# A change to a kernel

A Trainium2 kernel in raw Bass. Each change is traced through the code before it is run; then its result is given, and at the end why.

## The inputs

The reference program's inputs, by name, type and shape:

~~~text
x: float32 [8, 112, 256]
ctx_1024: float32 [8, 375, 256]
g_xattn: float32 [2]
g_ffn: float32 [2]
L0_xattn_Wq: float32 [256, 256]
L0_xattn_Wkv: float32 [256, 512]
L0_xattn_Wp: float32 [256, 256]
L0_xattn_bp: float32 [256]
L0_xattn_ln_g: float32 [16]
L0_xattn_ln_b: float32 [16]
L0_ffn_weight: float32 [256, 256]
L0_ffn_aux_weight1: float32 [256, 256]
L0_ffn_aux_weight2: float32 [256, 256]
L0_ffn_bias: float32 [256]
L1_xattn_Wq1: float32 [256, 512]
L1_xattn_Wk1: float32 [256, 512]
L1_xattn_Wv1: float32 [256, 512]
L1_xattn_Wk2: float32 [256, 512]
L1_xattn_Wv2: float32 [256, 512]
L1_xattn_Wo: float32 [512, 256]
L1_xattn_bo: float32 [256]
L1_ffn_gate_w: float32 [8, 256]
L1_ffn_gate_up_proj: float32 [8, 2048, 256]
L1_ffn_down_proj: float32 [8, 256, 1024]
~~~

## The kernel

This version passes the check below. Parts that the changes do not touch are left out, as marked.

~~~python
import itertools
import numpy as np
import concourse.bass as bass
from concourse import mybir
from contextlib import ExitStack
F = mybir.dt.float32
FR = mybir.dt.float32r
I32 = mybir.dt.int32
U32 = mybir.dt.uint32
ALU = mybir.AluOpType
ACT = mybir.ActivationFunctionType
AX = mybir.AxisListType
NB, NQ, NC, D = 8, 112, 375, 256
H0, H1 = 16, 8
NT = NB * NQ
NE, NI = 8, 1024
KT1 = [(0, 112), (112, 125), (237, 125), (362, 125)]
EPS = 1e-5
NO_ROW = 4096
ROW = D + 2
class Order:
    def __init__(self):
        self.entries, self.ordinal, self.total = [], {}, {}
    def put(self, stage, *i):
        self.total[stage] = self.total.get(stage, 0) + 1
        self.ordinal[(stage, *i)] = self.total[stage]
        self.entries.append((stage, *i))
    def n(self, stage, *i):
        return self.ordinal[(stage, *i)]
class Engine:
    def __init__(self, eng):
        self.eng, self.met = eng, [{}]
    def wait_ge(self, sem, value):
        if self.met[-1].get(sem.name, 0) < value:
            self.eng.wait_ge(sem, value)
            self.met[-1][sem.name] = value
def matmul3(e, out, a, b, start, stop):
    (ah, al), (bh, bl) = a, b
    e.matmul(out, ah, bh, start=start, stop=False)
    e.matmul(out, ah, bl, start=False, stop=False)
    return e.matmul(out, al, bh, start=False, stop=stop)
def f_(ap):
    return ap.bitcast(F)
NPAIR = NB * H1 // 2
LAST_A = 2 * NB - 1
SPLIT_FROM = 2
PAIRED = [(n, f) for n in range(NB, 2 * NB) for f in range(H1 // 2)]
NQUAD = NB * H0 // 4
BANK_USERS = ("xt", "kp", "v", "spk", "spq", "qt2", "ff0", "ff1", "ff2", "k1", "q1", "v1", "obT", "awT", "wo", "f2",
              "rt0", "rt4", "rb")
def emptied_by(stage, *i):
    other = {"rb": "rbc", "obT": "aw", "awT": "aT", "rt0": "rt1", "rt4": "rt5"}
    if stage in ("wo", "f2"):
        return "res", i[0] % NB, 2 if stage == "f2" else 1 if i[0] < NB else 3
    if stage in ("kp", "v"):
        return {"kp": "kq", "v": "vc"}[stage], i[0], i[1]
    return (other.get(stage, stage + "c"), *i)
QUAD = ((-0.75, "S0"), (0.52, "max0"), (3.51, "qt2"), (3.89, "qt2c"), (7.55, "st"), (8.59, "ex"), (10.69, "V0"))
FIRST = ((-30, "stats0", 0), (-29.76, "rs0", 0), (-29, "wq"), (-24.69, "norm", 0, 0), (-25, "gain"),
# ... lines 60 to 69 left out
PREP = ((-37.87, "cs"), (-35.37, "norm", 0), (-32.44, "kp", 1, 0), (-32.74, "xt", 0), (-30.56, "xtc", 0),
# ... lines 71 to 74 left out
VALUES = ((-14.52, "v", 1, 0), (-13.63, "vc", 1), (-0.32, "v", 0, 0), (2.34, "v", 0, 1), (6.34, "vc", 0))
# ... lines 76 to 79 left out
PAIR = ((0.31, "S"), (3.2, "sc"), (9.69, "T"), (13.33, "V"))
PAIR_LAST = ((-1.33, "S"), (4.41, "T"), (9.45, "V"))
# ... lines 82 to 92 left out
TAIL_LAST = ((1.58, "rv"), (4.84, "rb"), (6.92, "rbc"), (8.1, "aT"), (9.72, "wo"), (10.67, "res", 3),
             (12.58, "stats", 3), (13.49, "norm", 3), (14.22, "xt", 3), (14.48, "xtc", 3), (18.76, "rt0"),
             (18.07, "rt1"), (18.88, "rt2"), (19.96, "rt3"), (22.21, "rt4"), (24.61, "rt5"))
SPLIT = ((4.0, 0), (4.72, 1), (6.9, 2), (15.65, 3), (15.74, 4), (22.13, 5))
WARM = {("kp", 0, 1, 0): 36, ("spk", 0, 0): 26, ("spk", 0, 2): 24, ("xt", NB - 1, 3): 18, ("rt4", NB - 1): 26, ("xin", 0): 56}
def attention_order():
    order, timed = Order(), []
    TQ, TP, TL = 5.5, 6.4, 4.4
    T1 = TQ * NQUAD + 4
    def at(time, *entry):
        timed.append((time, len(timed), entry))
# ... lines 104 to 137 left out
def expert_order():
# ... lines 139 to 146 left out
    for c in range(3):
        put("load", 2, c)
    put("xin", 0)
    units = [(x, dc) for x in range(NE) for dc in range(4)]
    for i in range(len(units) + 2):
        if i < len(units):
# ... lines 153 to 156 left out
            if dc == 2 and x + 1 < NE:
                put("xin", x + 1)
                if x + 2 < NE:
                    put("pair", x + 2)
# ... lines 161 to 183 left out
def build(nc, A, out):
    ctx = ExitStack()
    with ctx:
        def sb(name, shape, dt=F):
            return ctx.enter_context(nc.sbuf_tensor(name, shape, dt))
        sems = {}
        def s(name):
            if name not in sems:
                sems[name] = ctx.enter_context(nc.semaphore("s_" + name))
            return sems[name]
        def overlay(size, *groups):
            made = {}
            for group in groups:
                with ExitStack() as own:
                    for name, n, dt in group:
                        made[name] = own.enter_context(nc.sbuf_tensor(name, [128, n], dt))
            sb(groups[0][0][0] + "_all", [128, size])
            return made
        ps = ctx.enter_context(nc.psum_tensor("ps", [128, 8, 512], F))
        ident = sb("ident", [128, 128])
        X = sb("X", [NQ, NB, D])
        XN = sb("XN", [NQ, NB, ROW])
# ... lines 206 to 213 left out
        B = overlay(30720,
# ... lines 215 to 224 left out
        def tile(name, *shape):
            a = B[name][0:shape[0], :]
            if len(shape) == 3:
                a = a.rearrange("p (a b) -> p a b", a=shape[1])
            if len(shape) == 4:
                a = a.rearrange("p (a b c) -> p a b c", a=shape[1], b=shape[2])
            return a
        CT, ZT = tile("CT", 128, 2, 3000), tile("ZT", 128, 4 * ROW)
        KT = [tile(f"KT{i}", 128, 4, 376) for i in range(2)]
        QA, QB = ([tile(f"{n}{i}", 128, 448) for i in range(2)] for n in ("QA", "QB"))
        KN = [tile(f"KN{i}", 125, 4, 512) for i in range(2)]
        kraw = tile("kraw", 125, 2, 512)
        V0 = [tile(f"V0{i}", 125, 3, 512) for i in range(2)]
        KK = [tile(f"KK{i}", 128, 8, 488) for i in range(2)]
        QL = [tile(f"QL{i}", 128, 2, 4, NQ) for i in range(2)]
        VV = [tile(f"VV{i}", 125, 4, 512) for i in range(2)]
        W1 = {n: tile(n, 128, 2, 512) for n in w1n}
        WO = tile("WO", 128, 4, 256)
        WR, WL = [B[f"WR{i}"] for i in range(3)], [B[f"WL{i}"] for i in range(3)]
        WH = [B[f"WH{i}"] for i in range(2)]
        WS, XGf = overlay(3584, [("WS", 3584, F)], [("XGf", 3584, FR)]).values()
        XTf, XTo = overlay(1792, [("XT", 1792, F)], [("XTo", 1536, FR)]).values()
        XT = XTf[:, :].rearrange("p (a b) -> p a b", a=2)
        def cols(o, a, b):
            return WS[:, o:o + a * b].rearrange("p (a b) -> p a b", a=a)
        Wq0, Wkv, Wp = cols(0, 2, 256), cols(512, 2, 512), cols(1536, 2, 256)
        FW = [cols(2048 + 512 * i, 2, 256) for i in range(3)]
        GW = sb("GW", [128, 2, NE])
        bias = sb("bias", [NQ, 3, D])
        PF = sb("P", [128, 5120])
        P = PF[0:NQ, 0:2048].rearrange("p (a b) -> p a b", a=4)
        PT = PF[:, 2048:4736].rearrange("p (a b) -> p a b", a=6)
        PQ = PF[0:125, 1088:5120].rearrange("p (a b) -> p a b", a=3)
# ... lines 258 to 268 left out
        FT, FC = (S2[:, o:o + 512].rearrange("p (a b) -> p a b", a=2) for o in (2048, 2560))
        tt = sb("tt", [NQ, 2, D])
        G, Bt = (S2[0:NQ, i * 256:(i + 1) * 256] for i in range(2))
        CS = [tile(f"CS{i}", 128, 2, 2, 376) for i in range(2)]
# ... lines 273 to 275 left out
        R = {n: sb("r_" + n, [NQ, NB, NE]) for n in ("p", "e1", "o1", "e2", "o2", "p2", "m", "t", "u")}
# ... lines 277 to 284 left out
        tri, ones = sq[0:NQ, 0, 0:NQ], sq[0:NQ, 1, 0:NQ]
        XN2s = [(t[0:NQ, 0:k * ROW].rearrange("p (a b) -> p a b", a=k), k) for t, k in
                ((B["XN2a"], 5), (B["XN2b"], 1), (S2[:, 3072:4096], 2))]
        XN2 = [t[:, i, :] for t, k in XN2s for i in range(k)]
        EX = sb("EX", [128, NE, 3, 2])
        rows_i = sb("rows_i", [128, NE, 3], I32)
        xs = nc.dram_tensor("xs", [NE * NT, ROW], F).ap()
        result = out.rearrange("b q d -> (b q) d")
        def weight(x, t_):
            return EX[:, x, t_, 0:1]
        def result_rows(x, t_):
            return bass.IndirectOffsetOnAxis(ap=rows_i[:, x, t_:t_ + 1], axis=0)
        def scatter_add(e, rows, src):
            return e.indirect_dma_start(result, rows, src, None, bounds_check=NT - 1, oob_is_err=False, compute_op=ALU.add)
        PTf = PF[:, 1536:5120]
        HS = PTf[:, 0:1024]
        SG, H32 = (PTf[:, o:o + 1024].rearrange("p (a b) -> p a b", a=2) for o in (1024, 2048))
        HT = HTf[:, 0:3072].rearrange("p (j v n) -> p j v n", j=3, v=2)
        HTo = (HTf[:, 3072:4096], XTo[:, 0:1024])
        XGT = XGf[:, 0:2048].rearrange("p (j v n) -> p j v n", j=2, v=2)
        XGTo = XTo[:, 1024:1536].rearrange("p (v n) -> p v n", v=2)
        YSo = PTf[:, 3072:3328]
        YS = cols(2048, 4, 256)
        XG = PF[:, 0:1280].rearrange("p (a b) -> p a b", a=5)
# ... lines 309 to 318 left out
        def bank(*entry):
            return 5 + bank_use[entry][0]
        def bank_sem(*entry):
            return s(f"bank{bank_use[entry][0]}")
        def emptied(*entries):
            values = {}
            for entry in entries:
                k, n = bank_use[entry]
                values[k] = max(values.get(k, 0), n)
            return [(s(f"bank{k}"), v) for k, v in values.items()]
        PAIRS = [(0, 1), (2, 3), (4, 7)]
        pair_use = {}
        for entry in moe.entries:
            if entry[0] in ("xin", "up"):
                pair_use[entry] = len(pair_use)
        def pair_done(*entry):
            u = pair_use[entry]
            return s(f"pair{u % 3}"), u // 3 + 1
        def pair(n, f):
            return (n - NB) * (H1 // 2) + f
        def scores_of(n):
            return pair(n, H1 // 2)
        def first_layer_left(w, b):
            w.wait_ge(s("st"), 4 * (NB - 1 + b))
            w.wait_ge(s("av0"), 4 * (NB - 1 + b))
        def split_done(x, c):
            return s("wl"), 6 * x + c + 1
        ONES_SET, PS_SET, ZT_SET, KV_SET, Q_SET, G_SET = 2, 6, 6, 12, 18, 20
        ID_SET, MH_SET, V0_SET, KN1_SET, PAD_SET = 2, 3, 8, 10, 12
        def heads(tile_):
            return tile_.rearrange("p (h d) -> p h d", d=32)
        def keep_warm(e, w, *entry):
            w.wait_ge(s("pool0"), ID_SET)
            for _ in range(WARM.get(entry, 0)):
                e.transpose(ps[:, 0, 0:128], ident[:, :], ident[:, :])
        def context0(e, to, b, j, cs):
            off = j * 125
            for k in range(2):
                if b < SPLIT_FROM:
                    t = e.matmul(to, CT[:, k, b * NC + off:b * NC + off + 125], Wkv[:, k, cs], start=(k == 0),
                                 stop=(k == 1))
                else:
                    t = matmul3(e, to, [CS[b % 2][:, v, k, off:off + 125] for v in range(2)],
                                [W_[:, k, cs] for W_ in Wkvs], k == 0, k == 1)
            return t
        def tensor_attention(e, w):
            def take(*entry):
                k, n = bank_use[entry]
                if n > 1:
                    w.wait_ge(s(f"bank{k}"), n - 1)
                return 5 + k
# ... lines 370 to 648 left out
                elif stage == "rt0":
                    b, = i
                    bk = take(stage, b)
                    w.wait_ge(s("in_GW"), 16)
                    for sem_, v in emptied(("xt", b, 3)):
                        w.wait_ge(sem_, v)
                    for k in range(2):
                        t = e.matmul(ps[0:NQ, bk, 0:8], XT[:, k, b * NQ:(b + 1) * NQ], GW[:, k, :],
                                     start=(k == 0), stop=(k == 1))
                    t.then_inc(s("rt0"), 1)
                elif stage == "rt4":
                    b, = i
                    bk = take(stage, b)
                    w.wait_ge(s("rconst"), 7)
                    w.wait_ge(s("rchain"), 24 * b + 13)
                    e.matmul(ps[0:NQ, bk, 0:8], tri[:, :], R["m"][:, b, :], start=True, stop=True)
                    t = e.matmul(ps[0:NQ, bk, 8:16], ones[:, :], R["m"][:, b, :], start=True, stop=True)
                    t.then_inc(s("rt4"), 1)
        def tensor_experts(e, w):
            w.wait_ge(s("prob"), 2 * NPAIR)
            w.wait_ge(s("pt_act"), NPAIR)
            w.wait_ge(s("pt_dve"), NPAIR)
            w.wait_ge(s("aT1"), NB)
            for sem_, v in emptied(*bank_use):
                w.wait_ge(sem_, v)
            count = []
            for stage, *i in moe.entries:
                keep_warm(e, w, stage, *i)
                if stage == "xin":
                    x, = i
                    u, j = pair_use[(stage, x)], x % 2
                    bk = PAIRS[u % 3][0]
                    if u >= 3:
                        w.wait_ge(s(f"pair{u % 3}"), u // 3)
                    for t_ in range(2):
                        w.wait_ge(s(f"xg{2 * j + t_}"), 32 * (x // 2 + 1))
                        for k in range(2):
                            t = e.transpose(ps[:, bk, k * 256 + t_ * 128:k * 256 + t_ * 128 + 128],
                                            XG[:, 2 * j + t_, k * 128:(k + 1) * 128], ident[:, :])
                    t.then_inc(s("xin"), 1)
                elif stage == "up":
                    x, dc = i
                    if dc == 2:
                        count.append(count_of(e, w, x))
                    u, j = pair_use[(stage, x, dc)], x % 2
                    if u >= 3:
                        w.wait_ge(s(f"pair{u % 3}"), u // 3)
                    w.wait_ge(*pair_done("xin", x))
                    for part in range(2):
                        for c2 in range(2):
                            for k in range(2):
                                o = k * 2048 + part * 1024 + (2 * dc + c2) * 128
                                w.wait_ge(*split_done(x, o // 1024))
                                t = matmul3(e, ps[:, PAIRS[u % 3][part], c2 * 256:(c2 + 1) * 256],
                                            [WH[x % 2][:, o:o + 128], WL[x % 3][:, o:o + 128]],
                                            [XGT[:, j, v, k * 256:(k + 1) * 256] for v in range(2)], k == 0, k == 1)
                        t.then_inc(s("gate" if part == 0 else "up"), 1)
                elif stage == "down":
                    x, dc = i
                    u = 4 * x + dc
                    w.wait_ge(s("hid"), u + 1)
                    w.wait_ge(*split_done(x, 4 + dc // 2))
                    for t_ in range(2):
                        if dc == 0 and x > 0:
                            w.wait_ge(s(f"yc{t_}"), x)
                        for c2 in range(2):
                            o, wo = c2 * 256 + t_ * 128, 4096 + (2 * dc + c2) * 256
                            t = matmul3(e, ps[:, 5 + t_, 0:256], [HT[:, u % 3, v, o:o + 128] for v in range(2)],
                                        [WH[x % 2][:, wo:wo + 256], WL[x % 3][:, wo:wo + 256]],
                                        dc == 0 and c2 == 0, dc == 3 and c2 == 1)
                        t.then_inc(s("down"), 1)
                elif stage == "over":
                    x, = i
                    with e.If(count[x] > 256):
                        w.met.append(dict(w.met[-1]))
                        pairs_out(w, x)
                        w.wait_ge(s("yc0"), x + 1)
                        w.wait_ge(s("yc1"), x + 1)
                        w.wait_ge(s("xg4"), 32 * (x + 1))
                        tensor_tile(e, w, (WH[x % 2], WL[x % 3]), x)
                        w.met.pop()
                    skipped(e, s("tile_pe"), 6 * x, 6)
                elif stage == "far":
                    count.append(count_of(e, w, NE))
                    with e.If(count[NE] > 384):
                        w.met.append(dict(w.met[-1]))
                        for x in range(NE):
                            with e.If(count[x] > 384):
                                w.met.append(dict(w.met[-1]))
                                pairs_out(w, NE - 1)
                                w.wait_ge(s("yc0"), NE)
                                w.wait_ge(s("yc1"), NE)
                                w.wait_ge(s("far_wl"), 6 * (x + 1))
                                for k in range(4):
                                    w.wait_ge(s("far_x"), 32 * (4 * x + k + 1))
                                    tensor_tile(e, w, (WH[0], WL[0]), NE + 4 * x + k)
                                w.met.pop()
                            skipped(e, s("tile_pe"), 6 * (NE + 4 * x), 24)
                        w.met.pop()
        def counts(e, w):
            return [count_of(e, w, x) for x in range(NE + 1)]
        def count_of(e, w, x):
            w.wait_ge(s("cnt"), 1)
            return e.value_load(cnt[0:1, x:x + 1], min_val=0, max_val=NT)
        def pairs_out(w, x):
            before = [pair_use[q] for q in moe.entries[:moe.entries.index(("over", x))] if q in pair_use]
            for k in range(3):
                w.wait_ge(s(f"pair{k}"), 1 + max(u // 3 for u in before if u % 3 == k))
        def sent_before(w, x, k):
            if k:
                w.wait_ge(s(f"far_y{x}"), 16 * k)
            else:
                w.wait_ge(s("tile_y"), 16 * NE)
                w.wait_ge(s("far_done"), x)
        def skipped(e, sem, before, by):
            with e.Else():
                if before:
                    e.wait_ge(sem, before)
                e.sem_inc(sem, by)
        def tensor_tile(e, w, W, k):
            pe, act, dve = s("tile_pe"), s("tile_act"), s("tile_dve")
            for c in range(2):
                t = e.transpose(ps[:, 5, c * 128:(c + 1) * 128], XG[:, 4, c * 128:(c + 1) * 128], ident[:, :])
            t.then_inc(pe, 1)
            w.wait_ge(dve, 5 * k + 1)
            for q in range(2):
                for part in range(2):
                    for z in range(2):
                        o = z * 2048 + part * 1024 + q * 512
                        t = matmul3(e, ps[:, 2 * q + part, :], [XGTo[:, v, z * 128:(z + 1) * 128] for v in range(2)],
                                    [W_[:, o:o + 512] for W_ in W], z == 0, z == 1)
                t.then_inc(pe, 1)
            for q, bk in ((0, 4), (1, 7)):
                w.wait_ge(dve, 5 * k + 2 + q)
                for c in range(4):
                    t = e.transpose(ps[:, bk, c * 128:(c + 1) * 128], HS[:, (4 * q + c) * 128:(4 * q + c + 1) * 128],
                                    ident[:, :])
                t.then_inc(pe, 1)
            for c in range(8):
                w.wait_ge(dve, 5 * k + 4 + c // 4)
                t = matmul3(e, ps[:, 6, 0:256], [HTo[v][:, c * 128:(c + 1) * 128] for v in range(2)],
                            [W_[:, 4096 + c * 256:4352 + c * 256] for W_ in W], c == 0, c == 7)
            t.then_inc(pe, 1)
            w.wait_ge(act, 6 * k + 6)
        def vector_start(e, w):
            e.memset(KN[0], 0.0).then_inc(s("dve0"), 1)
            w.wait_ge(s("dve0"), 1)
            e.memset(KN[0][:, 0:3, :].rearrange("p t (h d) -> p (t h) d", d=32)[:, :, 16:17], 1.0).then_inc(s("dve0"), 1)
            e.memset(ps[:, 5:8, :], 0.0).then_inc(s("dve0"), 1)
            e.memset(ZT, 0.0).then_inc(s("dve0"), 1)
            e.memset(ps[:, 2:4, :], 0.0).then_inc(s("dve0"), 1)
            w.wait_ge(s("dve0"), 4)
            e.memset(ZT.rearrange("p (a b) -> p a b", b=ROW)[:, :, D + 1:ROW], float(NO_ROW)).then_inc(s("dve0"), 1)
            centre_weights(e, w, Wkv, "in_Wkv", PS_SET)
        def centre_weights(e, w, W, what, at):
            w.wait_ge(s(what), 16)
            for k in range(2):
                h = W[:, k, 0:256].rearrange("p (h d) -> p h d", d=16)
                e.tensor_reduce(S2[:, 960:976], h, AX.X, ALU.add).then_inc(s("dve0"), 1)
                w.wait_ge(s("dve0"), at + 1)
                e.tensor_scalar(S2[:, 976:992], S2[:, 960:976], 1.0 / 16, None, ALU.mult).then_inc(s("dve0"), 1)
                w.wait_ge(s("dve0"), at + 2)
                e.tensor_tensor(h, h, S2[:, 976:992].unsqueeze(2).to_broadcast([128, 16, 16]),
                                ALU.subtract).then_inc(s("dve0"), 1)
                at += 3
            w.wait_ge(s("dve0"), at)
# ... lines 815 to 970 left out
        def context_split(stage, b):
            return b - SPLIT_FROM + 1 if stage == "cs" else NB - SPLIT_FROM + b + 1
        def weights_split(stage, k):
            if stage == "wkv":
                cs = slice(256 * k, 256 * k + 256)
                return Wkv[:, :, cs], Wkvs[0][:, :, cs], Wkvs[1][:, :, cs], k + 1
            return W1["Wv2" if k else "Wk2"], *W2s[k], k + 3
        radd_order = [(x[1], x[2] if x[0] == "res" else 2) for x in order.entries
                      if x[0] == "radd" or x[0] == "res" and x[2] != 2]
        def radd_value(b, r):
            return radd_order.index((b, r)) + 1
        def keys_copy(e, w, b, j):
            w.wait_ge(s("spk"), o_("spk", b, j))
            if b >= 2:
                w.wait_ge(s("sc0"), 4 * (b - 1))
                w.wait_ge(s("st"), 4 * (b - 1))
            dst = KT[b % 2][:, :, j * 125:(j + 1) * 125]
            src = ps[:, bank("spk", b, j), 0:500].rearrange("p (g n) -> p g n", g=4)
            if j == 2:
                t = e.activation(dst, src, ACT.Copy)
            else:
                t = e.tensor_copy(dst, src)
            t.then_inc(bank_sem("spk", b, j), 1)
# ... lines 994 to 1059 left out
        def first_of(e, w, at, src, v, eq, mx, oh):
            w.wait_ge(s("rchain"), at)
            e.tensor_reduce(v, src, AX.X, ALU.max).then_inc(s("rchain"), 1)
            w.wait_ge(s("rchain"), at + 1)
            e.scalar_tensor_tensor(eq, src, v, dec[:, :], ALU.is_equal, ALU.mult).then_inc(s("rchain"), 1)
            w.wait_ge(s("rchain"), at + 2)
            e.tensor_reduce(mx, eq, AX.X, ALU.max).then_inc(s("rchain"), 1)
            w.wait_ge(s("rchain"), at + 3)
            e.tensor_scalar(oh, eq, mx, None, ALU.is_equal).then_inc(s("rchain"), 1)
        def vector_experts(e, w):
            w.wait_ge(s("rt4"), NB)
            for sem_, v in emptied(("rt4", NB - 1)):
                w.wait_ge(sem_, v)
            e.tensor_tensor(R["t"][:, 0, :], base_[:, 0, :], ebase[:, :], ALU.subtract).then_inc(s("cnt0"), 1)
            w.wait_ge(s("cnt0"), 1)
            e.tensor_copy(cnt[:, 0:NE], R["t"][:, 0, :]).then_inc(s("cnt0"), 1)
            e.tensor_reduce(r1["d"][:, 0:1], R["t"][:, 0, :], AX.X, ALU.max).then_inc(s("cnt0"), 1)
            w.wait_ge(s("cnt0"), 3)
            e.tensor_copy(cnt[:, NE:NE + 1], r1["d"][:, 0:1]).then_inc(s("cnt"), 1)
            count = counts(e, w)
            for stage, *i in moe.entries:
                if stage == "split":
                    split_low(e, w, *i)
                elif stage == "xin":
                    x, = i
                    u, j = pair_use[(stage, x)], x % 2
                    w.wait_ge(s("xina"), x + 1)
                    e.tensor_tensor(XGT[:, j, 1, :], ps[:, PAIRS[u % 3][0], :], f_(XGT[:, j, 0, :]),
                                    ALU.subtract).then_inc(s(f"pair{u % 3}"), 1)
                elif stage == "up":
                    x, dc = i
                    u, n = pair_use[(stage, x, dc)], 4 * x + dc
                    w.wait_ge(s("up"), n + 1)
                    w.wait_ge(s("silu"), n + 1)
                    e.tensor_tensor(H32[:, n % 2, :], SG[:, n % 2, :], ps[:, PAIRS[u % 3][1], :],
                                    ALU.mult).then_inc(s(f"pair{u % 3}"), 1)
                elif stage == "hid":
                    x, n = i[0], 4 * i[0] + i[1]
                    w.wait_ge(s("hhi"), n + 1)
                    e.tensor_tensor(HT[:, n % 3, 1, :], H32[:, n % 2, :], f_(HT[:, n % 3, 0, :]),
                                    ALU.subtract).then_inc(s("hid"), 1)
                elif stage == "down" and i[1] == 3:
                    x, k = i[0], 2 * (i[0] % 2)
                    w.wait_ge(s("down"), 2 * (4 * x + 3) + 1)
                    if x >= 2:
                        w.wait_ge(s(f"y{k}"), 16 * (x // 2))
                    e.tensor_scalar(YS[:, k, :], ps[:, 5, 0:256], weight(x, 0), None, ALU.mult).then_inc(s("yc0"), 1)
                    if x == NE - 1:
                        w.wait_ge(s("down"), 8 * NE)
                        w.wait_ge(s(f"y{k + 1}"), 16 * (x // 2))
                        e.tensor_scalar(YS[:, k + 1, :], ps[:, 6, 0:256], weight(x, 1), None,
                                        ALU.mult).then_inc(s("yc1"), 1)
                elif stage == "over":
                    x, = i
                    with e.If(count[x] > 256):
                        w.met.append(dict(w.met[-1]))
                        vector_tile(e, w, x)
                        w.met.pop()
                    skipped(e, s("tile_dve"), 5 * x, 5)
                elif stage == "far":
                    with e.If(count[NE] > 384):
                        w.met.append(dict(w.met[-1]))
                        for x in range(NE):
                            with e.If(count[x] > 384):
                                w.met.append(dict(w.met[-1]))
                                for c in range(6):
                                    cs = slice(c * 1024, (c + 1) * 1024)
                                    w.wait_ge(s("far_wh"), 6 * x + c + 1)
                                    e.tensor_tensor(WL[0][:, cs], WR[0][:, cs], f_(WH[0][:, cs]),
                                                    ALU.subtract).then_inc(s("far_wl"), 1)
                                for k in range(4):
                                    vector_tile(e, w, NE + 4 * x + k)
                                w.met.pop()
                            with e.Else():
                                e.wait_ge(s("tile_dve"), 5 * (NE + 4 * x))
                                e.sem_inc(s("tile_dve"), 20)
                                if x:
                                    e.wait_ge(s("far_wl"), 6 * x)
                                e.sem_inc(s("far_wl"), 6)
                        w.met.pop()
        def vector_tile(e, w, k):
            pe, act, dve = s("tile_pe"), s("tile_act"), s("tile_dve")
            w.wait_ge(act, 6 * k + 1)
            e.tensor_tensor(XGTo[:, 1, :], ps[:, 5, 0:256], f_(XGTo[:, 0, :]), ALU.subtract).then_inc(dve, 1)
            for q in range(2):
                w.wait_ge(pe, 6 * k + 2 + q)
                w.wait_ge(act, 6 * k + 2 + q)
                e.tensor_tensor(HS[:, q * 512:(q + 1) * 512], SG[:, q, :], ps[:, 2 * q + 1, :], ALU.mult).then_inc(dve, 1)
            for q, bk in ((0, 4), (1, 7)):
                o = slice(q * 512, (q + 1) * 512)
                w.wait_ge(act, 6 * k + 4 + q)
                e.tensor_tensor(HTo[1][:, o], ps[:, bk, :], f_(HTo[0][:, o]), ALU.subtract).then_inc(dve, 1)
        def split_low(e, w, x, c):
            cs = slice(c * 1024, (c + 1) * 1024)
            w.wait_ge(s("wh"), 6 * x + c + 1)
            e.tensor_tensor(WL[x % 3][:, cs], WR[x % 3][:, cs], f_(WH[x % 2][:, cs]),
                            ALU.subtract).then_inc(s("wl"), 1)
        def scalar_start(e, w):
            e.dma_start(CT[:, :, 0:375], A["ctxT"].rearrange("(k p) n -> p k n", p=128)[:, :, 0:375]).then_inc(s("in_ct0"), 16)
            e.dma_start(Wq0[:, :, :], A["L0_xattn_Wq"].rearrange("(k p) n -> p k n", p=128)).then_inc(s("in_Wq"), 16)
            e.dma_start(G, A["lng16"].partition_broadcast(NQ)).then_inc(s("in_g"), 16)
            e.dma_start(Bt, A["lnb16"].partition_broadcast(NQ)).then_inc(s("in_bt"), 16)
            e.dma_start(gt[:, 0:2], A["g_xattn"].partition_broadcast(128)).then_inc(s("in_gx"), 16)
            e.dma_start(gt[:, 2:4], A["g_ffn"].partition_broadcast(128)).then_inc(s("in_gf"), 16)
            w.wait_ge(s("in_gx"), 16)
            w.wait_ge(s("in_gf"), 16)
            e.activation(tg[:, :], gt[:, :], ACT.Tanh).then_inc(s("act0"), 1)
# ... lines 1167 to 1328 left out
        def scalar_experts(e, w):
            w.wait_ge(s("rstd"), 2 * order.total["stats"])
            w.wait_ge(s("norm"), order.total["norm"])
            e.activation(ve[:, 0:1], mhalf[0:NQ, 0:1], ACT.Silu)
            w.wait_ge(s("rt4"), NB)
            count = counts(e, w)
            for stage, *i in moe.entries:
                if stage == "split":
                    if i == [1, 0]:
                        w.wait_ge(s("scores"), scores_of(2 * NB - 1))
                        w.wait_ge(s("av"), scores_of(2 * NB - 1))
                    split_high(e, w, *i)
                elif stage == "xin":
                    x, = i
                    w.wait_ge(s("xin"), x + 1)
                    e.activation(XGT[:, x % 2, 0, :], ps[:, PAIRS[pair_use[(stage, x)] % 3][0], :],
                                 ACT.Copy).then_inc(s("xina"), 1)
                elif stage == "up":
                    x, dc = i
                    n = 4 * x + dc
                    w.wait_ge(s("gate"), n + 1)
                    if n >= 2:
                        w.wait_ge(s("hid"), n - 1)
                    e.activation(SG[:, n % 2, :], ps[:, PAIRS[pair_use[(stage, x, dc)] % 3][0], :],
                                 ACT.Silu).then_inc(s("silu"), 1)
                elif stage == "hid":
                    n = 4 * i[0] + i[1]
                    w.wait_ge(*pair_done("up", *i))
                    if n >= 3:
                        w.wait_ge(s("down"), 2 * (n - 2))
                    e.activation(HT[:, n % 3, 0, :], H32[:, n % 2, :], ACT.Copy).then_inc(s("hhi"), 1)
                elif stage == "down" and i[1] == 3 and i[0] < NE - 1:
                    x, k = i[0], 2 * (i[0] % 2) + 1
                    w.wait_ge(s("down"), 2 * (4 * x + 3) + 2)
                    if x >= 2:
                        w.wait_ge(s(f"y{k}"), 16 * (x // 2))
                    e.activation(YS[:, k, :], ps[:, 6, 0:256], ACT.Copy, scale=weight(x, 1)).then_inc(s("yc1"), 1)
                elif stage == "over":
                    x, = i
                    with e.If(count[x] > 256):
                        w.met.append(dict(w.met[-1]))
                        pairs_out(w, x)
                        if x:
                            w.wait_ge(s("tile_y"), 16 * x)
                        scalar_tile(e, w, x, x)
                        w.met.pop()
                    skipped(e, s("tile_act"), 6 * x, 6)
                elif stage == "far":
                    with e.If(count[NE] > 384):
                        w.met.append(dict(w.met[-1]))
                        for x in range(NE):
                            with e.If(count[x] > 384):
                                w.met.append(dict(w.met[-1]))
                                pairs_out(w, NE - 1)
                                w.wait_ge(s("far_w"), 48 * (x + 1))
                                for c in range(6):
                                    cs = slice(c * 1024, (c + 1) * 1024)
                                    e.activation(WH[0][:, cs], WR[0][:, cs], ACT.Copy).then_inc(s("far_wh"), 1)
                                for k in range(4):
                                    sent_before(w, x, k)
                                    scalar_tile(e, w, NE + 4 * x + k, x)
                                w.met.pop()
                            with e.Else():
                                e.wait_ge(s("tile_act"), 6 * (NE + 4 * x))
                                e.sem_inc(s("tile_act"), 24)
                                if x:
                                    e.wait_ge(s("far_wh"), 6 * x)
                                e.sem_inc(s("far_wh"), 6)
                        w.met.pop()
        def scalar_tile(e, w, k, x):
            pe, act = s("tile_pe"), s("tile_act")
            w.wait_ge(pe, 6 * k + 1)
            e.activation(XGTo[:, 0, :], ps[:, 5, 0:256], ACT.Copy).then_inc(act, 1)
            for q in range(2):
                w.wait_ge(pe, 6 * k + 2 + q)
                e.activation(SG[:, q, :], ps[:, 2 * q, :], ACT.Silu).then_inc(act, 1)
            for q, bk in ((0, 4), (1, 7)):
                w.wait_ge(pe, 6 * k + 4 + q)
                e.activation(HTo[0][:, q * 512:(q + 1) * 512], ps[:, bk, :], ACT.Copy).then_inc(act, 1)
            w.wait_ge(pe, 6 * k + 6)
            e.activation(YSo, ps[:, 6, 0:256], ACT.Copy, scale=weight(x, 2)).then_inc(act, 1)
        def split_high(e, w, x, c):
            cs = slice(c * 1024, (c + 1) * 1024)
            w.wait_ge(s(f"wg{x % 3}{c // 2}"), 16 * (x // 3 + 1))
            if x >= 2:
                w.wait_ge(s("down"), 8 * (x - 1))
            e.activation(WH[x % 2][:, cs], WR[x % 3][:, cs], ACT.Copy).then_inc(s("wh"), 1)
        def pool_start(e, w):
            e.memset(ident[:, :], 0.0).then_inc(s("pool0"), 1)
            w.wait_ge(s("pool0"), 1)
            e.affine_select(out=ident[:, :], in_=ident[:, :], compare_op=ALU.not_equal, fill=1.0, base=0,
                            pattern=[[-1, 128]], channel_multiplier=1).then_inc(s("pool0"), 1)
            e.memset(mhalf[:, :], -0.5).then_inc(s("pool0"), 1)
            e.memset(YSo, 0.0).then_inc(s("pool0"), 1)
            for k in range(2):
                e.memset(V0[k], 0.0).then_inc(s("pool0"), 1)
                w.wait_ge(s("pool0"), 5 + 2 * k)
                e.memset(V0[k].rearrange("p b (h d) -> p (b h) d", d=32)[:, :, 16:17], 1.0).then_inc(s("pool0"), 1)
            e.memset(KN[1], 0.0).then_inc(s("pool0"), 1)
            w.wait_ge(s("pool0"), 9)
            e.memset(KN[1][:, 0:3, :].rearrange("p t (h d) -> p (t h) d", d=32)[:, :, 16:17], 1.0).then_inc(s("pool0"), 1)
            for k in range(2):
                e.tensor_copy(CS[k][:, :, :, NC:NC + 1], mhalf[:, 0:4].rearrange("p (v k n) -> p v k n", v=2, k=2)).then_inc(
                    s("pool0"), 1)
        def pool_attention(e, w):
            for stage, *i in order.entries:
                if stage == "rs0":
                    bs = slice(1, NB) if i[0] else slice(0, 1)
                    w.wait_ge(s("stats0"), 2 * bs.stop)
                    e.tensor_scalar(ve[:, bs], mv[:, bs, 1], EPS, None, ALU.add).then_inc(s("rstd0"), 1)
                    w.wait_ge(s("rstd0"), 2 * i[0] + 1)
                    e.tensor_tensor(rstd[:, bs], ve[:, bs], mhalf[0:NQ, bs], ALU.pow).then_inc(s("rstd0"), 1)
                elif stage == "stats":
                    b, r = i
                    k = 2 * o_("stats", b, r)
                    w.wait_ge(s("stats"), k)
# ... lines 1445 to 1468 left out
                elif stage == "rconst":
                    e.iota(ebi[:, 0, :], pattern=[[NT, NE]], base=0, channel_multiplier=0).then_inc(s("rconst"), 1)
                    e.iota(ebi[:, 1, :], pattern=[[-1, NE]], base=NE, channel_multiplier=0).then_inc(s("rconst"), 1)
                    w.wait_ge(s("rconst"), 1)
                    e.tensor_copy(ebase[:, :], ebi[:, 0, :]).then_inc(s("rconst"), 1)
                    w.wait_ge(s("rconst"), 2)
                    e.tensor_copy(dec[:, :], ebi[:, 1, :]).then_inc(s("rconst"), 1)
                    w.wait_ge(s("rconst"), 3)
                    e.tensor_copy(base_[:, 0, :], ebase[:, :]).then_inc(s("rconst"), 1)
                    w.wait_ge(s("ksc"), order.total["ksc"])
                    e.memset(ones[:, :], 1.0).then_inc(s("rconst"), 1)
                    w.wait_ge(s("rconst"), 6)
                    e.affine_select(out=tri[:, :], in_=ones[:, :], compare_op=ALU.is_ge, fill=0.0, base=-1,
                                    pattern=[[1, NQ]], channel_multiplier=-1).then_inc(s("rconst"), 1)
                    w.wait_ge(s("av0"), NQUAD)
                    w.wait_ge(s("kp"), order.total["kq"])
                    w.wait_ge(s("v"), order.total["vc"])
                    e.iota(token_i[:, :], pattern=[[NQ, NB]], base=0, channel_multiplier=1).then_inc(s("rconst"), 1)
                    w.wait_ge(s("rconst"), 8)
                    e.tensor_copy(XN[:, :, D + 1:ROW], token_i[:, :].unsqueeze(2)).then_inc(s("rconst"), 1)
                    b = 0
                    for to, n in XN2s:
                        e.tensor_copy(to[:, :, D + 1:ROW], token_i[:, b:b + n].unsqueeze(2)).then_inc(s("rconst"), 1)
                        b += n
                elif stage == "sc":
                    p = pair(*i)
                    w.wait_ge(s("rinv"), p + 1)
                    for z in range(2):
                        k = 2 * (p % 2) + z
                        e.tensor_scalar(P[:, k, 0:487], P[:, k, 0:487], rinv[:, k:k + 1], None,
                                        ALU.mult).then_inc(s("psc"), 1)
                elif stage == "rt5":
                    b, = i
                    w.wait_ge(s("norm"), o_("norm", b, 3))
                    w.wait_ge(s("zero"), 16 * 14)
                    w.wait_ge(s("xn2"), b + 1)
                    for z, (i_, rows) in enumerate(((i1, XN[:, b, :]), (i2, XN2[b]))):
                        w.wait_ge(s("rchain"), 24 * b + 21 + 3 * z)
                        e.indirect_dma_start(xs, bass.IndirectOffsetOnAxis(ap=i_[:, b:b + 1], axis=0), rows,
                                             None).then_inc(s("scatter"), 16)
        def rows_of(e, w, x):
            for k in (2 * (x % 2), 2 * (x % 2) + 1):
                w.wait_ge(s(f"xg{k}"), 32 * (x // 2 + 1))
            w.wait_ge(s("xg4"), 32 * (x + 1))
            e.tensor_copy(rows_i[:, x, :], EX[:, x, :, 1]).then_inc(s("rows"), 1)
            w.wait_ge(s("rows"), x + 1)
        def added(w, x):
            w.wait_ge(s("base"), 16 * NB)
            if x >= 0:
                for t_ in range(2):
                    w.wait_ge(s(f"y{2 * (x % 2) + t_}"), 16 * (x // 2 + 1))
                w.wait_ge(s("tile_y"), 16 * (x + 1))
        def pool_experts(e, w):
            for stage, *i in moe.entries:
                if stage == "rows":
                    rows_of(e, w, *i)
                elif stage == "sent":
                    x, = i
                    added(w, x - 1)
                    for t_ in range(2):
                        k = 2 * (x % 2) + t_
                        w.wait_ge(s(f"yc{t_}"), x + 1)
                        scatter_add(e, result_rows(x, t_), YS[:, k, :]).then_inc(s(f"y{k}"), 16)
                elif stage == "oversent":
                    x, = i
                    added(w, x - 1)
                    w.wait_ge(s("tile_act"), 6 * (x + 1))
                    scatter_add(e, result_rows(x, 2), YSo).then_inc(s("tile_y"), 16)
                    if x == 0:
                        most = count_of(e, w, NE)
                elif stage == "far":
                    with e.If(most > 384):
                        w.met.append(dict(w.met[-1]))
                        added(w, NE - 2)
                        added(w, NE - 1)
                        for x in range(NE):
                            with e.If(count_of(e, w, x) > 384):
                                w.met.append(dict(w.met[-1]))
                                for k in range(4):
                                    n = 4 * x + k
                                    w.wait_ge(s("far_x"), 32 * (n + 1))
                                    e.tensor_copy(rows_i[:, x, 2:3], EX[:, x, 2:3, 1]).then_inc(s("far_rows"), 1)
                                    w.wait_ge(s("far_rows"), n + 1)
                                    w.wait_ge(s("tile_act"), 6 * (NE + n + 1))
# ... lines 1553 to 1563 left out
            def pk(name):
                return A[name].rearrange("(k p) n -> p k n", p=128)
# ... lines 1566 to 1576 left out
                e.dma_start(FW[k][:, :, :], pk(n)).then_inc(s("in_FW"), 16)
            for n in w1n:
                e.dma_start(W1[n], pk("L1_xattn_" + n)).then_inc(s("in_" + n), 16)
            e.dma_start(WO, pk("L1_xattn_Wo")).then_inc(s("in_WO"), 16)
            e.dma_start(GW[:, :, :], pk("gate_wT")).then_inc(s("in_GW"), 16)
        def sync_attention(e, w):
            w.wait_ge(s("dve0"), ZT_SET)
            w.wait_ge(s("sc0"), 8)
            dz = xs.rearrange("(p r) d -> p (r d)", p=128)
            for k in range(14):
                e.dma_start(dz[:, k * 4 * ROW:(k + 1) * 4 * ROW], ZT).then_inc(s("zero"), 16)
            for b in range(NB - 2):
                store_base(e, w, b)
        def store_base(e, w, b):
            w.wait_ge(s("radd"), radd_value(b, 3))
            e.dma_start(out[b], X[:, b, :]).then_inc(s("base"), 16)
        def sync_experts(e, w):
            for stage, *i in moe.entries:
                if stage == "load":
                    x, c = i
                    w.wait_ge(s("v1"), order.total["v1"])
                    if x == 1:
                        w.wait_ge(s("scores"), scores_of(2 * NB - 2))
                        w.wait_ge(s("av"), scores_of(2 * NB - 2))
                    if x == 2:
                        w.wait_ge(s("scores"), scores_of(2 * NB - 1))
                        w.wait_ge(s("wo"), order.total["wo"])
                    if x >= 3:
                        w.wait_ge(s("down"), 8 * (x - 2))
                        w.wait_ge(s("tile_pe"), 6 * (x - 2))
                    src = A["dwnT"][x] if c == 2 else A["gupT"][x, :, c * 2048:(c + 1) * 2048]
                    e.dma_start(WR[x % 3][:, c * 2048:(c + 1) * 2048], src).then_inc(s(f"wg{x % 3}{c}"), 16)
                elif stage == "pair":
                    x, = i
                    w.wait_ge(s("scatter"), 32 * NB)
                    for t_ in range(2):
                        k = 2 * (x % 2) + t_
                        if x >= 2:
                            w.wait_ge(s("xin"), x - 1)
                        row = x * NT + t_ * 128
                        e.dma_start(XG[:, k, :], xs[row:row + 128, 0:D]).then_inc(s(f"xg{k}"), 16)
                        e.dma_start(EX[:, x, t_, :], xs[row:row + 128, D:ROW]).then_inc(s(f"xg{k}"), 16)
                    if x == 1:
                        for b in range(NB - 2, NB):
                            store_base(e, w, b)
                elif stage == "ahead":
                    x, = i
                    if x >= 1:
                        w.wait_ge(s("xg4"), 32 * x)
                        w.wait_ge(s("tile_pe"), 6 * (x - 1) + 1)
                    row = x * NT + 256
                    e.dma_start(XG[:, 4, :], xs[row:row + 128, 0:D]).then_inc(s("xg4"), 16)
                    e.dma_start(EX[:, x, 2, :], xs[row:row + 128, D:ROW]).then_inc(s("xg4"), 16)
                elif stage == "over" and i[0] == 0:
                    count = counts(e, w)
                elif stage == "far":
                    with e.If(count[NE] > 384):
                        w.met.append(dict(w.met[-1]))
                        for x in range(NE):
                            with e.If(count[x] > 384):
                                w.met.append(dict(w.met[-1]))
                                w.wait_ge(s("down"), 8 * NE)
                                w.wait_ge(s("xg4"), 32 * NE)
                                w.wait_ge(s("tile_pe"), 6 * NE)
                                sent_before(w, x, 0)
                                for c in range(3):
                                    src = A["dwnT"][x] if c == 2 else A["gupT"][x, :, c * 2048:(c + 1) * 2048]
                                    e.dma_start(WR[0][:, c * 2048:(c + 1) * 2048], src).then_inc(s("far_w"), 16)
                                for k in range(4):
                                    row = x * NT + 384 + 128 * k
                                    sent_before(w, x, k)
                                    e.dma_start(XG[:, 4, :], xs[row:row + 128, 0:D]).then_inc(s("far_x"), 16)
                                    e.dma_start(EX[:, x, 2, :], xs[row:row + 128, D:ROW]).then_inc(s("far_x"), 16)
                                w.met.pop()
                            with e.Else():
                                if x:
                                    e.wait_ge(s("far_x"), 128 * x)
                                    e.wait_ge(s("far_w"), 48 * x)
                                e.sem_inc(s("far_x"), 128)
                                e.sem_inc(s("far_w"), 48)
                        w.wait_ge(s("far_done"), NE)
                        w.met.pop()
        def sync_end(e, w):
            w.wait_ge(s("base"), 16 * NB)
            for k in range(4):
                w.wait_ge(s(f"y{k}"), 16 * (NE // 2))
            w.wait_ge(s("tile_y"), 16 * NE)
        block = ctx.enter_context(nc.Block())
        @block.sync
        def _(e):
            w = Engine(e)
            sync_start(e, w)
            sync_attention(e, w)
            sync_experts(e, w)
            sync_end(e, w)
        @block.gpsimd
        def _(e):
            w = Engine(e)
            pool_start(e, w)
            pool_attention(e, w)
            pool_experts(e, w)
        @block.scalar
        def _(e):
            w = Engine(e)
            scalar_start(e, w)
            scalar_attention(e, w)
            scalar_experts(e, w)
        @block.vector
        def _(e):
            w = Engine(e)
            vector_start(e, w)
            vector_attention(e, w)
            vector_experts(e, w)
        @block.tensor
        def _(e):
            w = Engine(e)
            tensor_attention(e, w)
            tensor_experts(e, w)
def kernel(**inputs):
    import concourse.bacc as _bacc
    from concourse.bass_utils import run_bass_kernel_spmd as _run
    a = {k: np.asarray(v) for k, v in inputs.items()}
    host = {n: a[n] for n in a if n not in ("ctx_1024", "L0_xattn_ln_g", "L0_xattn_ln_b", "L1_ffn_gate_w",
                                            "L1_ffn_gate_up_proj", "L1_ffn_down_proj")}
    host["ctxT"] = a["ctx_1024"].reshape(NB * NC, D).T
    host["lng16"] = np.tile(a["L0_xattn_ln_g"], 16)
    host["lnb16"] = np.tile(a["L0_xattn_ln_b"], 16)
# ... lines 1704 to 1708 left out
    for name, v in host.items():
        v = np.ascontiguousarray(v)
        arrays[f"in_{name}"] = v
        args[name] = nc.dram_tensor(f"in_{name}", v.shape, mybir.dt.from_np(v.dtype), kind="ExternalInput").ap()
    out = nc.dram_tensor("out_0", (NB, NQ, D), F, kind="ExternalOutput").ap()
# ... lines 1714 to 1717 left out
~~~

## The check

Each version is built for the chip and then run in the instruction-level simulator with its race detector on. The run must end, and the outputs must be finite and agree with the reference within bounds. A version can fail by a data race, a semaphore race, a deadlock, NaN or inf, wrong values, a read of memory that it has not written, or a refusal by the build. The simulator fills memory that was never written with NaN and refuses most reads of bytes that still belong to an earlier tile.

## Change 1, to the kernel above

~~~diff
--- before.py
+++ after.py
@@ -681,7 +681,7 @@
                     if u >= 3:
                         w.wait_ge(s(f"pair{u % 3}"), u // 3)
                     for t_ in range(2):
-                        w.wait_ge(s(f"xg{2 * j + t_}"), 32 * (x // 2 + 1))
+                        w.wait_ge(s(f"xg{j}"), 16 * (x // 2 + 1))
                         for k in range(2):
                             t = e.transpose(ps[:, bk, k * 256 + t_ * 128:k * 256 + t_ * 128 + 128],
                                             XG[:, 2 * j + t_, k * 128:(k + 1) * 128], ident[:, :])
@@ -724,7 +724,7 @@
                         pairs_out(w, x)
                         w.wait_ge(s("yc0"), x + 1)
                         w.wait_ge(s("yc1"), x + 1)
-                        w.wait_ge(s("xg4"), 32 * (x + 1))
+                        w.wait_ge(s("xg4"), 16 * (x + 1))
                         tensor_tile(e, w, (WH[x % 2], WL[x % 3]), x)
                         w.met.pop()
                     skipped(e, s("tile_pe"), 6 * x, 6)
@@ -1103,6 +1103,7 @@
                     w.wait_ge(s("down"), 2 * (4 * x + 3) + 1)
                     if x >= 2:
                         w.wait_ge(s(f"y{k}"), 16 * (x // 2))
+                    w.wait_ge(s("wts"), 16 * NE)
                     e.tensor_scalar(YS[:, k, :], ps[:, 5, 0:256], weight(x, 0), None, ALU.mult).then_inc(s("yc0"), 1)
                     if x == NE - 1:
                         w.wait_ge(s("down"), 8 * NE)
@@ -1362,6 +1363,7 @@
                     w.wait_ge(s("down"), 2 * (4 * x + 3) + 2)
                     if x >= 2:
                         w.wait_ge(s(f"y{k}"), 16 * (x // 2))
+                    w.wait_ge(s("wts"), 16 * NE)
                     e.activation(YS[:, k, :], ps[:, 6, 0:256], ACT.Copy, scale=weight(x, 1)).then_inc(s("yc1"), 1)
                 elif stage == "over":
                     x, = i
@@ -1406,6 +1408,7 @@
                 w.wait_ge(pe, 6 * k + 4 + q)
                 e.activation(HTo[0][:, q * 512:(q + 1) * 512], ps[:, bk, :], ACT.Copy).then_inc(act, 1)
             w.wait_ge(pe, 6 * k + 6)
+            w.wait_ge(s("wts"), 16 * NE)
             e.activation(YSo, ps[:, 6, 0:256], ACT.Copy, scale=weight(x, 2)).then_inc(act, 1)
         def split_high(e, w, x, c):
             cs = slice(c * 1024, (c + 1) * 1024)
@@ -1507,9 +1510,7 @@
                         e.indirect_dma_start(xs, bass.IndirectOffsetOnAxis(ap=i_[:, b:b + 1], axis=0), rows,
                                              None).then_inc(s("scatter"), 16)
         def rows_of(e, w, x):
-            for k in (2 * (x % 2), 2 * (x % 2) + 1):
-                w.wait_ge(s(f"xg{k}"), 32 * (x // 2 + 1))
-            w.wait_ge(s("xg4"), 32 * (x + 1))
+            w.wait_ge(s("wts"), 16 * NE)
             e.tensor_copy(rows_i[:, x, :], EX[:, x, :, 1]).then_inc(s("rows"), 1)
             w.wait_ge(s("rows"), x + 1)
         def added(w, x):
@@ -1609,24 +1610,24 @@
                 elif stage == "pair":
                     x, = i
                     w.wait_ge(s("scatter"), 32 * NB)
-                    for t_ in range(2):
-                        k = 2 * (x % 2) + t_
-                        if x >= 2:
-                            w.wait_ge(s("xin"), x - 1)
-                        row = x * NT + t_ * 128
-                        e.dma_start(XG[:, k, :], xs[row:row + 128, 0:D]).then_inc(s(f"xg{k}"), 16)
-                        e.dma_start(EX[:, x, t_, :], xs[row:row + 128, D:ROW]).then_inc(s(f"xg{k}"), 16)
+                    j = x % 2
+                    if x >= 2:
+                        w.wait_ge(s("xin"), x - 1)
+                    e.dma_start(XG[:, 2 * j:2 * j + 2, :],
+                                xs[x * NT:x * NT + 256, 0:D].rearrange("(t p) d -> p t d", p=128)).then_inc(s(f"xg{j}"), 16)
                     if x == 1:
+                        for y in range(NE):
+                            e.dma_start(EX[:, y, :, :], xs[y * NT:y * NT + 384, D:ROW].rearrange(
+                                "(t p) d -> p t d", p=128)).then_inc(s("wts"), 16)
                         for b in range(NB - 2, NB):
                             store_base(e, w, b)
                 elif stage == "ahead":
                     x, = i
                     if x >= 1:
-                        w.wait_ge(s("xg4"), 32 * x)
+                        w.wait_ge(s("xg4"), 16 * x)
                         w.wait_ge(s("tile_pe"), 6 * (x - 1) + 1)
                     row = x * NT + 256
                     e.dma_start(XG[:, 4, :], xs[row:row + 128, 0:D]).then_inc(s("xg4"), 16)
-                    e.dma_start(EX[:, x, 2, :], xs[row:row + 128, D:ROW]).then_inc(s("xg4"), 16)
                 elif stage == "over" and i[0] == 0:
                     count = counts(e, w)
                 elif stage == "far":
@@ -1636,7 +1637,7 @@
                             with e.If(count[x] > 384):
                                 w.met.append(dict(w.met[-1]))
                                 w.wait_ge(s("down"), 8 * NE)
-                                w.wait_ge(s("xg4"), 32 * NE)
+                                w.wait_ge(s("xg4"), 16 * NE)
                                 w.wait_ge(s("tile_pe"), 6 * NE)
                                 sent_before(w, x, 0)
                                 for c in range(3):
~~~

### Trace

1. The hunks, in order:
   - `tensor_experts` "xin" now waits on `xg{j}` at `16 * (x // 2 + 1)`, where it waited on `xg{2j+t_}` at 32 per round.
   - The PE "over" wait on `xg4` counts 16 per expert.
   - `vector_experts` "down", `scalar_experts` "down" and `scalar_tile` each gain a wait on `wts` at `16 * NE` = 128.
   - `rows_of` drops its `xg` and `xg4` waits and waits on `wts`.
   - Sync "pair" loads `XG[:, 2j:2j+2, :]` in one DMA. At x = 1 it also loads `EX[:, y, :, :]` for all eight experts, each raising `wts` by 16.
   - "ahead" waits `16 * x` and no longer loads `EX`.
   - "far" waits `xg4` at `16 * NE`.

2. Shapes of the merged row load. The destination is `XG[:, 2 * j:2 * j + 2, :]`, [128, 2, 256]. The source is 256 rows by D = 256 columns, rearranged `(t p) d -> p t d`, also [128, 2, 256]. Element (p, t) is row x*896 + t*128 + p, the same as the old `row = x * NT + t_ * 128`. Partitions are dim 0 on the SBUF side, and t steps along the free axis. The Trainium skill (DMA: Bandwidth & Descriptors) warns of non-leading dims that step partitions; here that stepping is on the DRAM side. Legal, and equal in content.

3. Shapes of the `EX` loads. `EX` is [128, 8, 3, 2], so `EX[:, y, :, :]` is [128, 3, 2]. The source is rows y*896 to y*896+383, columns 256 and 257, viewed as [128, 3, 2]. For y = 7 the last row is 6655, under 7168. The last dim is a contiguous run of 2 fp32, as before. There are 384 short runs per DMA, far from the 65,535 limit per engine. Tile t of `EX` pairs with tile t of the rows.

4. Are the DRAM bytes ready when experts 2 to 7 are read this early? `w.wait_ge(s("scatter"), 32 * NB)` = 256 precedes the issue and covers all 16 scatters (two for each b). Those scatters ran after `w.wait_ge(s("zero"), 16 * 14)`, and the 14 stores fill 14*4 = 56 rows on each of 128 partitions, which is all 7168. Nothing printed writes `xs` later. The early read therefore sees final, initialised data.

5. Semaphore `xg0`, run by hand. Pair 0 raises it to 16, and PE xin 0 waits for 16. Pair 2 is issued after `w.wait_ge(s("xin"), 1)`. That increment belongs to the last transpose of xin 0, behind the PE's wait on 16. Pair 2 then raises it to 32, and xin 2 waits for 16*(1+1) = 32. Pair 6 is issued after xin ≥ 5 and raises it to 64; xin 6 waits for 64. `xg1` does the same for x = 1, 3, 5, 7, ending at 64 for xin 7. Only one DMA per semaphore is in flight, so no partial count from a later load can stand in for an earlier one. The same xin wait orders the overwrite of `XG` after its reads.

6. Eight DMAs share `wts` and may all be in flight. The Trainium skill warns, in the same DMA page, that an intermediate count does not identify which transfer landed. Does anything wait on an intermediate value? Every printed wait is `16 * NE` = 128, exactly the total, and no later DMA increments it. The warning's case does not arise.

7. Readers of `EX`:
   - Pool reads `EX[:, x, :, 1]` right after the `wts` wait.
   - Vector reads `weight(x, 0)` after it. At x = 7 `weight(x, 1)` follows on the same engine, with 128 already seen.
   - Scalar reads `weight(x, 1)` after its own wait.
   - `scalar_tile` waits inside the `If`, where `met` was pushed and is popped afterwards, so no cached value leaks from a skipped branch.

8. Semaphore `xg4`. Ahead 0 raises it to 16. Ahead 1 waits for 16 and for `tile_pe` ≥ 1. If expert 0 overflowed, that count comes from the PE transposes behind `w.wait_ge(s("xg4"), 16)`; otherwise it comes from the `Else`. So the raise to 32 cannot race a pending wait for 16. Ahead 4 waits for 64 and `tile_pe` ≥ 19; ahead 7 waits for 112 and `tile_pe` ≥ 37, and ends at 128. PE over 7 waits for 128. Counts agree throughout.

9. `rows_of` no longer waits for `xg4`. Does some buffer lose its only ordering? Its result touches `EX` and `rows_i` alone. `YS` is guarded by `yc0`, `yc1` and the `y` counts, `YSo` by `tile_act` and `tile_y`, and `XG[:, 4, :]` by `xg4` and `tile_pe`. One loose end is ahead 7: if count[7] ≤ 256 and no far path runs, nobody waits for its final 16. Its bytes have no later reader or writer and the semaphore has no later wait, so no conflicting pair follows from it.

10. The far path rewrites `EX[:, x, 2, :]`. Is it ordered against the `wts` load and the readers? Sync waits `xg4` ≥ 128, `down`, `tile_pe` ≥ 48 and, through `sent_before(w, x, 0)`, `tile_y` ≥ 128. The last of these follows Pool's `rows_of`, which waited for all of `wts`, and follows `tile_act`, which covers every `weight(x, 2)` read. The reads of new data wait on `far_x`, whose loads still give 32 per k. Ordered.

11. Deadlock? Pair 1 waits only for `scatter` before issuing `wts`, and none of its DMAs needs an expert result. The printed "pair" puts are x + 2 from x = 0, so pairs 0 and 1 lie in the omitted part of `expert_order`. Printed loads at x ≥ 3 wait for `down`; loads 1 and 2 wait only for attention work. The passing PE needs pair 1 for xin 1, put at (0, 2), before down 0 can be complete. Sync therefore reaches pair 1 without any result behind `wts`, and the waits in "down", "over" and "rows" stay acyclic.

12. Weighing. The renamed counters match their waits in the first, middle and last rounds, and shapes and rows match the old loads. The riskiest new access is the early read of all experts' columns D:ROW into `EX`, with a shared counter. It is closed on the writing side by `w.wait_ge(s("scatter"), 32 * NB)` and on the reading side by `w.wait_ge(s("wts"), 16 * NE)`. What remains is a hidden line that might use an old `xg` count, and the unawaited last `xg4` load. The forecast is a pass.

Verdict before the run: it passes the check (chance of passing: 88 in 100).

### Result

The version failed with a semaphore race.

~~~text
SemaphoreRace: The program ends on core 0 but no engine of the core is ordered after these semaphore increments. Wait for each on core 0 before the program ends (a plain Pool drain also waits for Pool's own DMAs):
  semaphore $133 s_xg4: SP (I-271) (incremented it to 128)
~~~

## Trying a fix

Step 9 found it: SP's ahead 7 load raises `s_xg4` to 128, and nobody waits for that when expert 7 does not overflow and no far path runs. The message rejects exactly this. An unconditional wait for `16 * NE` in `sync_end` supplies the missing order.

~~~diff
--- before.py
+++ after.py
@@ -1662,4 +1662,5 @@
             for k in range(4):
                 w.wait_ge(s(f"y{k}"), 16 * (NE // 2))
+            w.wait_ge(s("xg4"), 16 * NE)
             w.wait_ge(s("tile_y"), 16 * NE)
         block = ctx.enter_context(nc.Block())
~~~

Eight ahead loads of 16 give 128, and the far path adds nothing to `xg4`, so the closing wait is met on every path and orders SP after the last increment. It sits outside every `If`. `xg0` and `xg1` end at 64 behind PE waits, and `wts` ends at 128 behind several. The remaining risk is a race in another counter that this message hid; it looks small. Chance of passing: 90 in 100.

The patched version passed the check.

The pass confirms that the missing order on `xg4` was the only fault the check saw, since one added line cleared it. The patch cures that fault and keeps the whole change. It gives up only the freedom of sync to end before the last "ahead" load lands. An unconditional `xg4` wait at `16 * (x + 1)` in `rows_of` would also serve, but would hold Pool earlier. The patched version was not run on a chip.

## Why change 1 failed

The rule comes from the message: before the program ends, some engine must be ordered after each DMA's semaphore increment. In the passing kernel, Pool's unconditional `w.wait_ge(s("xg4"), 32 * (x + 1))` in `rows_of` covered it, reaching 256 at x = 7; change 1 removed it. When neither the "over" branch of expert 7 nor the far path runs, nothing reads the last loaded rows, so the outputs are then not endangered.

The trace in hindsight. Step 9 went wrong at its close. It found the exact place, "nobody waits for its final 16", and then dismissed it with "no conflicting pair follows from it". That assumed that an increment matters only when a later access or wait depends on it. The end of the program is also a point that must be ordered after a DMA's increment.

The code gave the clue. `sync_end` gathers `base`, the four `y` counts and `tile_y`, and in the failing version does not name `xg4`. The removed Pool wait stood outside any `If`, while both remaining waits for 128 stand inside one.

Step 8's "PE over 7 waits for 128" leaves out that condition, although its arithmetic holds. Step 12 repeated "the unawaited last `xg4` load" as a residual doubt and still forecast a pass. Step 10 says that `tile_y` follows Pool's `rows_of`; that relies on the order of "rows" and "oversent" entries, which is not printed. The other counts, 128 for `wts`, 64 for `xg0` and `xg1`, recount correctly.

To carry over. When a change removes a wait on a DMA's semaphore or moves it into a branch, check that some engine is still ordered after each of the DMA increments on every path before the program ends, even if the loaded bytes have no reader.
